# A change to a kernel

A Trainium2 kernel in raw Bass. Each change is traced through the code before it is run; then its result is given, and at the end why.

## The inputs

From the reference program:

~~~python
kernel_name = 'mk_flamingo_gated_d1_seqx_r8_543a25'
~~~

The reference program's inputs, by name, type and shape:

~~~text
x: float32 [128, 64, 128]
ctx_1024: float32 [128, 64, 128]
mask_BxSxS2_bk1: bool [128, 64, 64]
g_xattn: float32 [1]
g_ffn: float32 [1]
L0_xattn_Wq: float32 [128, 128]
L0_xattn_bq: float32 [128]
L0_xattn_Wk: float32 [128, 128]
L0_xattn_bk: float32 [128]
L0_xattn_Wv: float32 [128, 128]
L0_xattn_bv: float32 [128]
L0_ffn_gate_w: float32 [8, 128]
L0_ffn_w1: float32 [8, 128, 128]
L0_ffn_w2: float32 [8, 128, 128]
L0_ffn_w3: float32 [8, 128, 128]
L0_ffn_sw1: float32 [128, 128]
L0_ffn_sw2: float32 [128, 128]
L0_ffn_sw3: float32 [128, 128]
L0_ffn_expert_bias: float32 [8]
~~~

## The kernel

This version passes the check below. Parts that the changes do not touch are left out, as marked.

~~~python
from contextlib import ExitStack
import numpy as np
import concourse.bass as bass
from concourse import mybir
F32 = mybir.dt.float32
F32R = mybir.dt.float32r
U8 = mybir.dt.uint8
U32 = mybir.dt.uint32
I32 = mybir.dt.int32
ALU = mybir.AluOpType
ACT = mybir.ActivationFunctionType
X = mybir.AxisListType.X
P = 128
BATCHES, SEQ, DIM = 128, 64, 128
EXPERTS, TOP_K = 8, 2
TOKENS = BATCHES * SEQ
TILE = P
TILES = 4
GROUP = TILES * TILE
GROUPS = TOKENS // GROUP
ALL_TILES = GROUPS * TILES
PAIR = TILE // SEQ
EPS = 1e-5
SCALE = float(np.float32(1.0) / np.sqrt(np.float32(DIM)))
MASKED = -1e9
FAR = -3e38
PAIRS = EXPERTS * (EXPERTS - 1) // 2
REGION = TOKENS
RECORD = 264
X_AT, S_AT, Q_AT, ID_AT = DIM, 2 * DIM, 2 * DIM + 2, 2 * DIM + 4
# ... lines 31 to 37 stand in the diff
NOWHERE = TOKENS
ROUND = float(3 * 2 ** 22 * TILE)
WCOLS = 3 * DIM
# ... lines 41 to 62 stand in the diff
def slot_count(q):
    return sum(in_quad(k) for k in range(q % SLOTS, q + 1, SLOTS))
def build(nc, x, ctx_t, mask, w_qk, w_v, b_qk, bv_row, bias_row, gates, w_exp, w_sh, out):
    stack = ExitStack()
    with stack:
        def sb(name, shape, dt=F32):
            return stack.enter_context(nc.sbuf_tensor(name, shape, dt))
        def sem(name):
            return stack.enter_context(nc.semaphore(name))
        def ring(name, n, shape, dt=F32):
            whole = sb(name, [P, n] + shape, dt)
            return [whole[:, i] for i in range(n)]
        scratch = nc.dram_tensor("scratch", (PAIRS * REGION + TILE, RECORD), F32, kind="Internal").ap()
        heads = scratch[:PAIRS * REGION].rearrange("(c r) k -> r c k", c=PAIRS)
        rec = sb("rec", [P, ALL_TILES, RECORD])
        nT2 = ring("nT2", 2, [GROUP])
        w = sb("w", [P, EXPERTS, WCOLS])
# ... lines 80 to 84 left out
        bqk, bv, bv_hi, bv_parts = sb("bqk", [P, 2]), sb("bv", [2, DIM]), sb("bv_hi", [2, DIM], F32R), sb("bv_parts", [2, DIM], F32R)
        bias_all = sb("bias_all", [P, EXPERTS])
        gate_in, gate_t = sb("gate_in", [P, 2]), sb("gate_t", [P, 2])
# ... lines 88 to 96 stand in the diff
        first_of = sb("first_of", [P, 6])
        nowhere = sb("nowhere", [P, 4], U32)
        blank = sb("blank", [P, RECORD])
        masked = sb("masked", [P, TILES, SEQ])
        mask_sb = sb("mask_sb", [P, ALL_TILES, SEQ], U8)
        ctx_in = ring("ctx_in", 4, [GROUP])
        stats1, stats2, moments1, moments2 = (sb(n, [P, ALL_TILES, k]) for n, k in (("stats1", 6), ("stats2", 6), ("moments1", 2), ("moments2", 2)))
        var1, var2, rstd1, rstd2, nbias1, nbias2 = (sb(n, [P, ALL_TILES]) for n in ("var1", "var2", "rstd1", "rstd2", "nbias1", "nbias2"))
        nT = ring("nT", 2, [GROUP])
        kT, vals = ring("kT", 2, [GROUP]), ring("vals", 3, [TILES, DIM])
# ... lines 107 to 121 stand in the diff
        whole, tiles_of, ends, early_tiles = (sb(n, [P, PAIRS]) for n in ("whole", "tiles_of", "ends", "early_tiles"))
        le, own_cat, own_facts = sb("le", [P, PAIRS + 1]), sb("own_cat", [P, PAIRS]), sb("own_facts", [P, 5, PAIRS])
# ... lines 124 to 126 left out
        sh_th, sh_act, sh_T = sb("sh_th", [P, GROUP]), sb("sh_act", [P, GROUP]), ring("sh_T", 2, [GROUP])
        got = ring("got", SLOTS, [4, RECORD])
        gT = ring("gT", 3, [TILE])
        act, hid, hT = ring("act", 3, [2, DIM]), ring("hid", 3, [2, DIM]), ring("hT", 3, [2, TILE])
        y_sb = ring("y_sb", SLOTS, [4, DIM])
        banks = [stack.enter_context(nc.psum_tensor(f"bank{i}", [P, GROUP], F32)) for i in range(8)]
        nT_bank, k_bank, v_bank, s_bank, dT_bank, at_bank, n2_bank, side_bank = banks
        gate_ps, back_ps = n2_bank[:, :TILE], n2_bank[:, TILE:2 * TILE]
# ... lines 135 to 141 left out
        mask_in = [sem(f"mask_in{k}") for k in range(2)]
        ident_made, half_made, own_made, fill_made, ones_made, tri_made, iota_made, ids_made, nowhere_made, blank_made, heads_blank, restart_made = (
            sem(n) for n in ("ident_made", "half_made", "own_made", "fill_made", "ones_made", "tri_made", "iota_made",
                             "ids_made", "nowhere_made", "blank_made", "heads_blank", "restart_made"))
        tanh_g, gate_own_made, wsh2_made, wq_made, fold_done, fold_made, cast_made, count_made = (
            sem(n) for n in ("tanh_g", "gate_own_made", "wsh2_made", "wq_made", "fold_done", "fold_made", "cast_made",
                             "count_made"))
        stats1_made, moments1_made, var1_made, neg1_made, rstd1_made, nbias1_made, first_made, ahead_made = (
            sem(n) for n in ("stats1_made", "moments1_made", "var1_made", "neg1_made", "rstd1_made", "nbias1_made", "first_made", "ahead_made"))
        stats2_made, moments2_made, var2_made, neg2_made, rstd2_made, nbias2_made, rec_made = (
            sem(n) for n in ("stats2_made", "moments2_made", "var2_made", "neg2_made", "rstd2_made", "nbias2_made", "rec_made"))
        nT_done, nT_made, k_done, v_done, k_made, v_made = (
            sem(n) for n in ("nT_done", "nT_made", "k_done", "v_done", "k_made", "v_made"))
        scores_done, scores_made, max_made, exp_made, inv_made, scale_made, diag_made = (
# ... lines 156 to 163 stand in the diff
        sh_up_done, sh_gate_done, sh_th_made, sh_act_made, sh_T_made, sh_down_done, sh_out_made = (
            sem(n) for n in ("sh_up_done", "sh_gate_done", "sh_th_made", "sh_act_made", "sh_T_made", "sh_down_done", "sh_out_made"))
        got_in = [sem(f"got_in{i}") for i in range(SLOTS)]
        sent = [sem(f"sent{i}") for i in range(SLOTS)]
        ids_fixed, gT_done, gT_made, up_done, gate_done, act_made, hid_made, hT_done, hT_made, y_done, y_made = (
            sem(n) for n in ("ids_fixed", "gT_done", "gT_made", "up_done", "gate_done", "act_made", "hid_made", "hT_done", "hT_made",
                             "y_done", "y_made"))
        row_of = lambda g: rec[:, TILES * g:TILES * (g + 1), X_AT:X_AT + DIM]
        x_tiles = x.rearrange("(t p) d -> p t d", p=P)
        by_tile = lambda ap: ap[:, :].rearrange("p (t d) -> p t d", t=TILES)
        tile_at = lambda t: slice(t * TILE, (t + 1) * TILE)
        def sync(sp):
            def load_x(g):
                sp.dma_start(row_of(g), x_tiles[:, TILES * g:TILES * (g + 1), :]).then_inc(x_in[g], 16)
            def load_ctx(g):
                if g >= 4:
                    sp.wait_ge(k_done, g - 3)
                    sp.wait_ge(v_done, g - 3)
                sp.dma_start(ctx_in[g % 4], ctx_t[:, g * GROUP:(g + 1) * GROUP]).then_inc(ctx_come[g % 4], 16)
            regs = [sp.alloc_register(f"row{j}") for j in range(4)]
            def gather(q):
# ... lines 185 to 187 left out
                at = [sp.snap(r, min_val=0, max_val=PAIRS * REGION) for r in regs]
                for j in range(in_quad(q)):
                    sp.dma_start(got[q % SLOTS][:, j, :], scratch[bass.ds(at[j], TILE), :]).then_inc(got_in[q % SLOTS], 16)
            def load_mask(k, lo, hi):
                sp.dma_start(mask_sb[:, lo:hi, :], mask[:, lo:hi, :]).then_inc(mask_in[k], 16)
            load_x(0)
            sp.dma_start(wqk[:, :], w_qk).then_inc(qk_in, 16)
            load_ctx(0)
            sp.dma_start(wv[:, :], w_v).then_inc(v_in, 16)
            load_x(1)
            load_ctx(1)
            load_mask(0, 0, 2 * TILES)
            load_x(2)
            load_ctx(2)
            load_x(3)
            load_ctx(3)
            load_mask(1, 2 * TILES, ALL_TILES)
# ... lines 205 to 212 stand in the diff
            for g in range(9, GROUPS):
                load_ctx(g)
                if g == 10:
                    sp.dma_start(w[:, :, :], w_exp).then_inc(w_in, 16)
            for k, (lo, hi) in enumerate(PARTS):
                sp.wait_ge(table_made, TABLE_OPS[k + 1])
                sp.wait_ge(recs_stored[k], 16 * TILES * (EARLY_GROUPS, GROUPS - EARLY_GROUPS)[k])
                for q in range(lo // 4, hi // 4):
# ... lines 221 to 223 left out
        def tensor(pe):
            def attend(g):
# ... lines 226 to 230 left out
                    pe.wait_ge(sh_out_made, g - 2)
                for t in range(TILES):
# ... lines 233 to 239 stand in the diff
                    done = pe.transpose(nT_bank[:, tile_at(t)], rec[:, TILES * g + t, :DIM], ident[:, :])
                done.then_inc(nT_done, 1)
            def make_scores(g):
# ... lines 243 to 246 left out
                for t in range(TILES):
                    for b in range(PAIR):
                        at = slice(t * TILE + b * SEQ, t * TILE + (b + 1) * SEQ)
                        done = pe.matmul(s_bank[b * SEQ:(b + 1) * SEQ, t * SEQ:(t + 1) * SEQ], nT[g % 2][:, at], kT[g % 2][:, at],
                                         start=True, stop=True)
                done.then_inc(scores_done, 1)
# ... lines 253 to 261 left out
            def project_v(g):
# ... lines 263 to 269 left out
                pe.matmul(v_bank[:, :], ones_r[0:2, :], bv_parts[:, :].unsqueeze(1).to_broadcast([2, TILES, DIM]), start=True, stop=False)
                for t in range(TILES):
                    done = pe.matmul(v_bank[:, tile_at(t)], ctx_in[g % 4][:, tile_at(t)], wv[:, :], start=False, stop=(t == TILES - 1))
                done.then_inc(v_done, 1)
            def turn_probs(g):
# ... lines 275 to 277 left out
                for t in range(TILES):
                    done = pe.transpose(dT_bank[:, tile_at(t)], diag[g % 2][:, t, :], ident[:, :])
                done.then_inc(diagT_done, 1)
# ... lines 281 to 287 stand in the diff
            def make_gates(g):
                pe.wait_ge(nT2_made, g + 1)
                if g == 0:
                    pe.wait_ge(wsh_in, 16)
                for t in range(TILES):
                    done = pe.matmul(gate_ps[t * GATE_ROWS:(t + 1) * GATE_ROWS, :], wsh[:, 3 * DIM:], nT2[g % 2][:, tile_at(t)],
                                     start=True, stop=True)
                done.then_inc(gates_done, 1)
            def turn_gates(g):
# ... lines 297 to 303 stand in the diff
                    pe.wait_ge(cast_made, 2)
# ... lines 305 to 311 stand in the diff
                if k == 0:
                    pe.wait_ge(nT_made, GROUPS)
                pe.matmul(count_banks[k][:, 0:PAIRS], ones[:, :], running[:, :].bitcast(F32), start=True, stop=True).then_inc(counts_done, 1)
            def lay_table(k):
                n = PARTS[k][1] - PARTS[k][0]
                pe.wait_ge(table_made, TABLE_OPS[k] + 12)
                for j, column in enumerate((t_row[:, :], mine[:, 2:3], mine[:, 3:4])):
                    done = pe.matmul(count_banks[k][0:1, 64 + j * n:64 + (j + 1) * n], column, ident[:, :n], start=True, stop=True)
                if k:
                    pe.wait_ge(table_made, TABLE_OPS[k] + 14)
                    done = pe.matmul(count_banks[k][:, 64 + 3 * n:64 + 4 * n], low_bc[:, :], ident[:, :n], start=True, stop=True)
                done.then_inc(tabs_done, 1)
            def shared_up(g):
                pe.wait_ge(nT2_made, g + 1)
# ... lines 326 to 334 left out
            def shared_down(g):
# ... lines 336 to 341 left out
                for t in range(TILES):
                    done = pe.matmul(at_bank[:, tile_at(t)], sh_T[g % 2][:, tile_at(t)], wsh2[:, :], start=True, stop=True)
                done.then_inc(sh_down_done, 1)
            regs = [[pe.alloc_register(f"expert{k}_{j}") for j in range(4)] for k in range(2)]
            experts = {}
            def load_experts(i):
                pair = regs[i // 2 % 2]
                pe.load(pair, w_tab[0:1, i:i + 2, :].rearrange("o t e -> o (t e)"))
                for j in range(4):
                    experts[i + j // 2, j % 2] = pe.snap(pair[j], min_val=0, max_val=EXPERTS - 1)
            def turn_sorted(i):
# ... lines 353 to 359 stand in the diff
                pe.wait_ge(*(act_made, 2 * (i - 1)) if i >= 2 else ((sh_act_made, GROUPS), (exp_made, TILES * GROUPS))[i])
                for e in range(2):
# ... lines 362 to 367 left out
            def turn_hidden(i):
# ... lines 369 to 371 left out
                for e in range(2):
                    done = pe.transpose(hT_bank[:, tile_at(e)], hid[i % 3][:, e, :], ident[:, :])
                done.then_inc(hT_done, 1)
            def layer2(i):
                pe.wait_ge(hT_made, i + 1)
                pe.wait_ge(*(y_made, i) if i else (sh_out_made, GROUPS))
                for e in range(2):
                    done = pe.matmul(y_bank[:, :DIM], hT[i % 3][:, e, :], w[:, bass.ds(experts[i, e], 1), 2 * DIM:],
                                     start=(e == 0), stop=(e == 1))
                done.then_inc(y_done, 1)
# ... lines 382 to 386 left out
            for s in range(STEPS):
# ... lines 388 to 392 left out
                    turn_probs(s - 3)
                if 6 <= s:
# ... lines 395 to 404 stand in the diff
                    turn_again(s - 5)
                if 1 <= s <= GROUPS:
# ... lines 407 to 409 left out
                if 5 <= s < GROUPS + 5:
                    shared_up(s - 5)
                    make_gates(s - 5)
# ... lines 413 to 418 stand in the diff
            turn_sorted(1)
            for i in range(SORTED + 2):
# ... lines 421 to 427 left out
                    turn_sorted(i + 2)
                if 1 <= i <= SORTED:
# ... lines 430 to 440 stand in the diff
                ac.wait_ge(nbias1_made, g + 1)
                for t in range(TILES * g, TILES * (g + 1)):
                    ac.activation(rec[:, t, :DIM], rec[:, t, X_AT:X_AT + DIM], ACT.Identity, bias=nbias1[:, t:t + 1],
                                  scale=rstd1[:, t:t + 1]).then_inc(first_made, 1)
            def norm_again(g):
                ac.wait_ge(nbias2_made, g + 1)
                ac.wait_ge(nT_done, g + 1)
                for t in range(TILES * g, TILES * (g + 1)):
                    ac.activation(rec[:, t, :DIM], rec[:, t, X_AT:X_AT + DIM], ACT.Identity, bias=nbias2[:, t:t + 1],
                                  scale=rstd2[:, t:t + 1]).then_inc(rec_made, 1)
# ... lines 451 to 458 left out
            ac.dma_start(bias_all[:, :], bias_row.to_broadcast([P, EXPERTS])).then_inc(bias_in, 16)
            ac.wait_ge(gates_in, 16)
            ac.activation(gate_t[:, :], gate_in[:, :], ACT.Tanh).then_inc(tanh_g, 1)
            norm_first(0)
            ac.wait_ge(fold_done, 1)
            ac.activation(mT[:, :], at_bank[:, 0:DIM], ACT.Copy, scale=SCALE).then_inc(fold_made, 1)
            ac.activation(u_col[:, :], at_bank[:, DIM:DIM + 1], ACT.Copy, scale=SCALE).then_inc(fold_made, 1)
            ac.wait_ge(fold_made, 2)
            ac.wait_ge(ones_made, 1)
            norm_first(1)
            for s in range(1, STEPS):
                if 5 <= s < GROUPS + 5:
                    norm_again(s - 5)
# ... lines 472 to 479 stand in the diff
                    if g >= 2:
                        ac.wait_ge(scores_done, g - 1)
                    ac.activation(nT[g % 2], nT_bank[:, :], ACT.Identity, bias=ones[:, 0:1]).then_inc(nT_made, 1)
                if 2 <= s < GROUPS + 2:
# ... lines 484 to 488 left out
                    for t in range(TILES):
                        ac.activation(probs[g % 2][:, t, :], s_bank[:, t * SEQ:(t + 1) * SEQ], ACT.Exp, bias=neg_max[g % 2][:, t:t + 1],
# ... lines 491 to 501 left out
                if 1 <= s <= GROUPS:
# ... lines 503 to 506 left out
                    ac.activation(vals[g % 3], by_tile(v_bank), ACT.Copy).then_inc(v_made, 1)
                if 3 <= s < GROUPS + 3:
# ... lines 509 to 512 left out
                    ac.activation(diagT[g % 2], by_tile(dT_bank), ACT.Copy).then_inc(diagT_made, 1)
                if 5 <= s < GROUPS + 5:
                    g = s - 5
                    ac.wait_ge(sh_up_done, g + 1)
                    ac.activation(sh_th[:, :], up_banks[0][:, :], ACT.Tanh, scale=0.5).then_inc(sh_th_made, 1)
                    ac.wait_ge(gates_done, g + 1)
# ... lines 519 to 524 stand in the diff
                if i < SORTED:
                    for e in range(2):
# ... lines 527 to 529 left out
                        ac.activation(act[i % 3][:, e, :], up_banks[i % 2][:, tile_at(e)], ACT.Silu,
                                      scale=got[i // 4 % SLOTS][:, i % 4, S_AT + e:S_AT + e + 1]).then_inc(act_made, 1)
# ... lines 532 to 539 left out
        def vector(dve):
# ... lines 541 to 556 left out
            def row_scales(g):
                full = [P, TILES, PAIR]
# ... lines 559 to 563 left out
                dve.tensor_tensor(row_scale[g % 2], row_inv[g % 2].unsqueeze(2).to_broadcast(full),
                                  gate_own[:, :].unsqueeze(1).to_broadcast(full), ALU.mult).then_inc(scale_made, 1)
            def mask_scores(g):
                at = s_bank[:, :TILES * SEQ].rearrange("p (t k) -> p t k", t=TILES)
# ... lines 568 to 570 left out
                dve.copy_predicated(at, mask_sb[:, TILES * g:TILES * (g + 1), :], masked[:, :, :]).then_inc(scores_made, 1)
                dve.wait_ge(scores_made, g + 1)
                if g >= 2:
# ... lines 574 to 664 stand in the diff
                dve.wait_ge(counts_done, k + 1)
                dve.tensor_scalar(whole[:, :], count, up, ROUND, ALU.add, ALU.add).then_inc(table_made, 1)
                dve.tensor_scalar(facts[:, 0, :], count, float(-TILE), 0.0, ALU.add, ALU.max).then_inc(table_made, 1)
                dve.wait_ge(table_made, past + 1)
                dve.tensor_scalar(whole[:, :], whole[:, :], -ROUND, 1.0 / TILE, ALU.add, ALU.mult).then_inc(table_made, 1)
                dve.wait_ge(table_made, past + 3)
                if k:
                    dve.wait_ge(early_made, 3)
                    dve.tensor_tensor(tiles_of[:, :], whole[:, :], early_tiles[:, :], ALU.subtract).then_inc(table_made, 1)
                else:
                    dve.tensor_copy(tiles_of[:, :], whole[:, :]).then_inc(table_made, 1)
                dve.wait_ge(table_made, past + 4)
                dve.tensor_tensor_scan(ends[:, :], ones[:, :PAIRS], tiles_of[:, :], 0.0, ALU.mult, ALU.add).then_inc(table_made, 1)
# ... lines 678 to 680 left out
            def describe_tiles(k):
                past, full = TABLE_OPS[k], [P, 5, PAIRS]
# ... lines 683 to 699 left out
            def write_table(k):
                (lo, hi), n = PARTS[k], PARTS[k][1] - PARTS[k][0]
                at = lambda j, m: count_banks[k][0:1, 64 + j * n:64 + (j + m) * n]
                dve.wait_ge(tabs_done, k + 1)
                dve.tensor_scalar(row_tab[:, lo:hi], at(0, 1), float(PAIRS * REGION), None, ALU.add).then_inc(table_made, 1)
                dve.tensor_copy(w_tab[:, lo:hi, :], at(1, 2).rearrange("o (e t) -> o t e", e=2)).then_inc(table_made, 1)
                if k:
                    at = count_banks[k][:, 64 + 3 * n:64 + 4 * n]
                    dve.tensor_scalar(pad[:, lo:hi], at, rank_of, None, ALU.is_gt).then_inc(table_made, 1)
# ... lines 709 to 715 left out
            def note_categories():
                full = [P, PAIRS, 6]
                first, second = facts[:, 2, :], facts[:, 3, :]
# ... lines 719 to 779 left out
            dve.tensor_scalar(gate_own[:, :], own_half[:, :], gate_t[:, 0:1], None, ALU.mult).then_inc(gate_own_made, 1)
            dve.wait_ge(gate_own_made, 1)
            stats_first((1,))
            for s in range(1, STEPS):
                if 6 <= s:
                    shared_hidden(s - 6)
                if 4 <= s < GROUPS + 4:
                    g = s - 4
                    dve.wait_ge(attn_done, g + 1)
                    dve.tensor_tensor(row_of(g), row_of(g), by_tile(at_bank), ALU.add).then_inc(rows_made, 1)
                if 2 <= s < GROUPS + 2:
# ... lines 791 to 813 stand in the diff
                    note_early()
                if s < len(AHEAD):
                    stats_first(AHEAD[s])
                if s == 5:
                    dve.tensor_scalar(first_of[:, :], steps_of, -0.5, 7.5, ALU.mult, ALU.add).then_inc(count_made, 1)
# ... lines 819 to 827 stand in the diff
                        if i == EARLY:
                            dve.wait_ge(nowhere_made, 1)
                            dve.wait_ge(table_made, TABLE_OPS[2])
                        fix_ids(i // 4)
                    for e in range(2):
# ... lines 833 to 836 left out
                        dve.scalar_tensor_tensor(hid[i % 3][:, e, :], gate_banks[i % 2][:, tile_at(e)],
                                                 got[i // 4 % SLOTS][:, i % 4, Q_AT + e:Q_AT + e + 1], act[i % 3][:, e, :],
# ... lines 839 to 851 stand in the diff
                lo, hi = groups[0], groups[-1] + 1
                at = slice(TILES * lo, TILES * hi)
                pool.wait_ge(moments1_made, TILES * hi)
                pool.tensor_scalar(var1[:, at], moments1[:, at, 1], EPS, None, ALU.add).then_inc(var1_made, hi - lo)
                pool.tensor_scalar(nbias1[:, at], moments1[:, at, 0], -1.0, None, ALU.mult).then_inc(neg1_made, hi - lo)
                pool.wait_ge(var1_made, hi)
                pool.tensor_tensor(rstd1[:, at], var1[:, at], neg_half[:, :TILES * (hi - lo)], ALU.pow).then_inc(rstd1_made, hi - lo)
                pool.wait_ge(rstd1_made, hi)
                pool.wait_ge(neg1_made, hi)
                pool.tensor_tensor(nbias1[:, at], nbias1[:, at], rstd1[:, at], ALU.mult).then_inc(nbias1_made, hi - lo)
            def apply_first(g):
                pool.wait_ge(nbias1_made, g + 1)
                for t in range(TILES * g, TILES * (g + 1)):
                    pool.tensor_scalar(rec[:, t, :DIM], rec[:, t, X_AT:X_AT + DIM], rstd1[:, t:t + 1], nbias1[:, t:t + 1],
                                       ALU.mult, ALU.add).then_inc(ahead_made, 1)
            def invert_again(g):
                at = slice(TILES * g, TILES * (g + 1))
# ... lines 869 to 876 left out
            def spread_probs(g):
                full = [P, TILES, PAIR, SEQ]
# ... lines 879 to 907 left out
            pool.iota(counts_i[:, 0:8], [[-1, EXPERTS]], base=EXPERTS, channel_multiplier=0).then_inc(iota_made, 1)
            pool.iota(counts_i[:, 8:36], [[1, PAIRS]], base=0, channel_multiplier=0).then_inc(iota_made, 1)
            pool.iota(counts_i[:, 36:64], [[1, PAIRS]], base=1 - PAIRS, channel_multiplier=0).then_inc(iota_made, 1)
            pool.iota(counts_i[:, 64:65], [[1, 1]], base=0, channel_multiplier=1).then_inc(iota_made, 1)
            pool.iota(counts_i[:, 65:71], [[1, 6]], base=1, channel_multiplier=0).then_inc(iota_made, 1)
            pool.iota(counts_i[:, 71:72], [[1, 1]], base=0, channel_multiplier=-1).then_inc(iota_made, 1)
# ... lines 914 to 922 stand in the diff
            pool.iota(blank[:, ID_AT:ID_AT + 1].bitcast(U32), [[0, 1]], base=NOWHERE, channel_multiplier=0).then_inc(blank_made, 1)
            pool.iota(nowhere[:, :], [[0, 4]], base=NOWHERE, channel_multiplier=0).then_inc(nowhere_made, 1)
            pool.wait_ge(ids_made, 1)
            pool.iota(rec[:, :, ID_AT].bitcast(U32), [[TILE, ALL_TILES]], base=0, channel_multiplier=1).then_inc(ids_made, 1)
            pool.wait_ge(ids_made, 2)
            pool.wait_ge(blank_made, 2)
            for s in range(1, STEPS):
# ... lines 930 to 932 left out
                    spread_probs(s - 2)
                if 4 <= s < GROUPS + 4:
# ... lines 935 to 942 stand in the diff
                    pool.tensor_scalar(wsh2[:, :], wsh[:, 2 * DIM:3 * DIM], gate_t[:, 1:2], 0.5, ALU.mult, ALU.mult).then_inc(wsh2_made, 1)
                for b, t in SCATTERS[s][1]:
# ... lines 945 to 961 left out
def kernel(**inputs):
# ... lines 963 to 965 left out
    down = lambda w: w.transpose(2, 0, 1)
# ... lines 967 to 987 left out
~~~

## The check

Each version is built for the chip and then run in the instruction-level simulator with its race detector on. The run must end, and the outputs must be finite and agree with the reference within bounds. A version can fail by a data race, a semaphore race, a deadlock, NaN or inf, wrong values, a read of memory that it has not written, or a refusal by the build. The simulator fills memory that was never written with NaN and refuses most reads of bytes that still belong to an earlier tile.

## Change 1, to the kernel above

~~~diff
--- before.py
+++ after.py
@@ -31,7 +31,7 @@
 SLOTS = 6
 SORTED = TOKENS // TILE + PAIRS - 1
 QUADS = -(-SORTED // 4)
-EARLY_GROUPS = 12
+EARLY_GROUPS = 11
 EARLY = (EARLY_GROUPS * GROUP - PAIRS * (TILE - 1)) // TILE // 4 * 4
 PARTS = ((0, EARLY), (EARLY, 4 * QUADS))
 TABLE_OPS = (0, 14, 14 + 17)
@@ -41,22 +41,32 @@
 GATE_ROWS = 32
 SHARED_COLS = 3 * DIM + GATE_ROWS
 STEPS = GROUPS + 6
-AHEAD = [()] + [(2,), (3, 4), (5, 6), (7, 8), (9, 10), (11, 12), (13, 14), (15,)]
-BATCH = 2
-N = TILES * BATCH
-ROUTES = [2 * b + 7 for b in range(GROUPS // BATCH)]
-EARLY_ROUTES = EARLY_GROUPS // BATCH
-COUNT_STEP = ROUTES[EARLY_ROUTES - 1] + 2
-ROUTE_OPS, COUNTED, ROUTED = 28, 23, 28
+AHEAD = [(), (2, 3), (4, 5), (6, 7), (8, 9, 10), (11, 12, 13), (14, 15)]
+ON_POOL = 9
+ACT_NORMS = {1: (2,), 2: (3,), 3: (4,), 4: (5, 6), 5: (7, 8)}
+POOL_NORMS = {4: (9,), 5: (10, 11), 6: (12, 13), 7: (14, 15)}
+ROUTES = [(0, 1)] + [(g, g + 2) for g in range(1, GROUPS - 1, 2)] + [(GROUPS - 1, GROUPS)]
+LAST = len(ROUTES) - 1
+RANKED = {hi + 5: b for b, (lo, hi) in enumerate(ROUTES) if b < LAST}
+SECOND, WEIGHED, PLACED = ({s + k: b for s, b in RANKED.items()} for k in (1, 1, 2))
+SIZES = (TILES, 2 * TILES)
+MOST = 2 * TILES
+EARLY_ROUTES = [hi for lo, hi in ROUTES].index(EARLY_GROUPS) + 1
+COUNT_STEP = EARLY_GROUPS + 7
+ROUTE_OPS, COUNTED, ROUTED = 27, 22, 27
+def tiles_of_batch(b):
+    lo, hi = ROUTES[b]
+    return range(TILES * lo, TILES * hi)
 def scatter_plan():
     plan, ready = {}, []
     for s in range(STEPS):
         n = 4 if s < GROUPS + 4 else len(ready)
         a, ready = ready[:n], ready[n:]
-        ready += [(b, t) for b, ranked in enumerate(ROUTES) if ranked + 2 == s for t in range(N * b, N * (b + 1))]
+        if s in PLACED:
+            ready += [(PLACED[s], t) for t in tiles_of_batch(PLACED[s])]
         m = 0 if s < GROUPS + 2 else len(ready)
         plan[s], ready = (a, ready[:m]), ready[m:]
-    return plan, ready + [(b, t) for b, ranked in enumerate(ROUTES) if ranked + 2 >= STEPS for t in range(N * b, N * (b + 1))]
+    return plan, ready + [(b, t) for b, (lo, hi) in enumerate(ROUTES) if hi + 7 >= STEPS for t in tiles_of_batch(b)]
 SCATTERS, LAST_SCATTERS = scatter_plan()
 def in_quad(q):
     return min(4, SORTED - 4 * q)
@@ -88,9 +98,9 @@
         ident, ones = sb("ident", [P, P]), sb("ones", [P, P])
         minus = sb("minus", [P, P])
         ones_r, minus_r = sb("ones_r", [P, P], F32R), sb("minus_r", [P, P], F32R)
-        restart = sb("restart", [P, PAIRS * N])
+        restart = {n: sb(f"restart{n}", [P, PAIRS * n]) for n in SIZES}
         own_half, gate_own = sb("own_half", [P, PAIR]), sb("gate_own", [P, PAIR])
-        neg_half = sb("neg_half", [P, 2 * TILES])
+        neg_half = sb("neg_half", [P, 3 * TILES])
         counts_i, counts_f = sb("counts_i", [P, 80], I32), sb("counts_f", [P, 80])
         desc, cat_id, cat_low, rank_of, steps_of = (counts_f[:, 0:8], counts_f[:, 8:36], counts_f[:, 36:64],
                                                     counts_f[:, 64:65], counts_f[:, 65:71])
@@ -107,15 +117,15 @@
         probs, diag, diagT = ring("probs", 2, [TILES, SEQ]), ring("diag", 2, [TILES, TILE]), ring("diagT", 2, [TILES, TILE])
         neg_max, row_sum, row_inv = ring("neg_max", 2, [TILES]), ring("row_sum", 2, [TILES]), ring("row_inv", 2, [TILES])
         row_scale = ring("row_scale", 2, [TILES, PAIR])
-        th = sb("th", [P, ALL_TILES, EXPERTS])
+        sig = sb("sig", [P, ALL_TILES, EXPERTS])
         gates_T = sb("gates_T", [P, TILE])
-        sig, ranked, hot = sb("sig", [P, N, EXPERTS]), sb("ranked", [P, N, EXPERTS]), sb("hot", [P, N, EXPERTS])
-        top, w1st, w2nd = sb("top", [P, N]), sb("w1st", [P, N]), sb("w2nd", [P, N])
-        w_pair, hots = sb("w_pair", [P, N, 2]), sb("hots", [P, N, 2, EXPERTS])
-        cat = sb("cat", [P, N])
-        cat_hot, so_far = ring("cat_hot", 2, [PAIRS * N], F32R), ring("so_far", 2, [PAIRS * N], F32R)
-        taken = sb("taken", [P, PAIRS * N])
-        place = sb("place", [P, N])
+        ranked, hot = sb("ranked", [P, MOST, EXPERTS]), sb("hot", [P, MOST, EXPERTS])
+        top, w1st, w2nd = sb("top", [P, MOST]), sb("w1st", [P, MOST]), sb("w2nd", [P, MOST])
+        w_pair, hots = sb("w_pair", [P, MOST, 2]), sb("hots", [P, MOST, 2, EXPERTS])
+        cat = sb("cat", [P, MOST])
+        cat_hot, so_far = ring("cat_hot", 2, [PAIRS * MOST], F32R), ring("so_far", 2, [PAIRS * MOST], F32R)
+        taken = sb("taken", [P, PAIRS * MOST])
+        place = sb("place", [P, MOST])
         running = sb("running", [P, PAIRS], F32R)
         spot = sb("spot", [P, ALL_TILES], U32)
         first_le, facts = sb("first_le", [P, PAIRS, 6]), sb("facts", [P, 5, PAIRS])
@@ -156,8 +166,8 @@
             sem(n) for n in ("scores_done", "scores_made", "max_made", "exp_made", "inv_made", "scale_made", "diag_made"))
         diagT_done, diagT_made, attn_done, rows_made = (
             sem(n) for n in ("diagT_done", "diagT_made", "attn_done", "rows_made"))
-        nT2_done, nT2_made, gates_done, gates_made, back_done, th_made, route_made, pos_done = (
-            sem(n) for n in ("nT2_done", "nT2_made", "gates_done", "gates_made", "back_done", "th_made", "route_made", "pos_done"))
+        nT2_done, nT2_made, gates_done, gates_made, back_done, sig_made, route_made, pos_done = (
+            sem(n) for n in ("nT2_done", "nT2_made", "gates_done", "gates_made", "back_done", "sig_made", "route_made", "pos_done"))
         recs_stored = [sem(f"recs_stored{k}") for k in range(2)]
         counts_done, facts_made, early_made, tabs_done, table_made = (
             sem(n) for n in ("counts_done", "facts_made", "early_made", "tabs_done", "table_made"))
@@ -205,8 +215,10 @@
             sp.dma_start(wsh[:, :], w_sh).then_inc(wsh_in, 16)
             for g in range(4, GROUPS):
                 load_x(g)
-                if g >= 7 and g % 2:
-                    load_ctx((g + 1) // 2)
+                if g == 9:
+                    load_ctx(4)
+            for g in range(5, 9):
+                load_ctx(g)
             sp.wait_ge(blank_made, 2)
             sp.dma_start(heads[:TILE], blank[:, :].unsqueeze(1).to_broadcast([P, PAIRS, RECORD])).then_inc(heads_blank, 16)
             sp.dma_start(scratch[PAIRS * REGION:], blank[:, :]).then_inc(heads_blank, 16)
@@ -233,7 +245,7 @@
                     done = pe.matmul(at_bank[:, tile_at(t)], diagT[g % 2][:, t, :], vals[g % 3][:, t, :], start=True, stop=True)
                 done.then_inc(attn_done, 1)
             def turn_normed(g):
-                pe.wait_ge(*((first_made, TILES * (g + 1)) if g < 2 else (ahead_made, TILES * (g - 1))))
+                pe.wait_ge(*((first_made, TILES * (g + 1)) if g < ON_POOL else (ahead_made, TILES * (g + 1 - ON_POOL))))
                 if g:
                     pe.wait_ge(nT_made, g)
                 for t in range(TILES):
@@ -281,7 +293,7 @@
             def turn_again(g):
                 pe.wait_ge(rec_made, TILES * (g + 1))
                 if g:
-                    pe.wait_ge(th_made, g)
+                    pe.wait_ge(sig_made, g)
                 for t in range(TILES):
                     done = pe.transpose(n2_bank[:, tile_at(t)], rec[:, TILES * g + t, :DIM], ident[:, :])
                 done.then_inc(nT2_done, 1)
@@ -297,7 +309,8 @@
                 pe.wait_ge(gates_made, g + 1)
                 pe.transpose(back_ps, gates_T[:, :], ident[:, :]).then_inc(back_done, 1)
             def find_places(b):
-                by_cat = lambda ap: ap[:, :N * PAIRS].rearrange("p (c t) -> p c t", t=N)
+                n = len(tiles_of_batch(b))
+                by_cat = lambda ap: ap[:, :n * PAIRS].rearrange("p (c t) -> p c t", t=n)
                 at = by_cat(side_bank)
                 pe.wait_ge(route_made, ROUTE_OPS * b + COUNTED)
                 if b == 0:
@@ -305,7 +318,7 @@
                 done = pe.matmul(at, minus_r[:, :], by_cat(cat_hot[b % 2]), start=True, stop=False)
                 done = pe.matmul(at, ones_r[:, :], by_cat(so_far[b % 2]), start=False, stop=(b == 0))
                 if b:
-                    done = pe.matmul(at, ones_r[:, :], running[:, :].unsqueeze(2).to_broadcast([P, PAIRS, N]), start=False, stop=True)
+                    done = pe.matmul(at, ones_r[:, :], running[:, :].unsqueeze(2).to_broadcast([P, PAIRS, n]), start=False, stop=True)
                 done.then_inc(pos_done, 1)
             def count_records(k):
                 pe.wait_ge(route_made, ROUTE_OPS * (EARLY_ROUTES, len(ROUTES))[k])
@@ -353,7 +366,7 @@
                 q = i // 4
                 if i % 4 == 0:
                     pe.wait_ge(got_in[q % SLOTS], 16 * slot_count(q))
-                pe.wait_ge(*(gT_made, i) if i else (th_made, GROUPS))
+                pe.wait_ge(*(gT_made, i) if i else (sig_made, GROUPS))
                 pe.transpose(gT_bank[:, :TILE], got[q % SLOTS][:, i % 4, :DIM], ident[:, :]).then_inc(gT_done, 1)
             def layer1(i):
                 pe.wait_ge(gT_made, i + 1)
@@ -395,10 +408,8 @@
                     turn_gates(s - 6)
                 if 1 <= s <= GROUPS:
                     turn_normed(s - 1)
-                if s - 2 in ROUTES:
-                    find_places(ROUTES.index(s - 2))
-                if s == COUNT_STEP + 1:
-                    lay_table(0)
+                if s in PLACED:
+                    find_places(PLACED[s])
                 if 1 <= s <= GROUPS:
                     project_k(s - 1)
                 if 5 <= s < GROUPS + 5:
@@ -413,6 +424,8 @@
                     shared_gate(s - 5)
                 if s == COUNT_STEP:
                     count_records(0)
+                if s == COUNT_STEP + 1:
+                    lay_table(0)
             pe.wait_ge(table_made, TABLE_OPS[1])
             pe.wait_ge(w_in, 16)
             turn_sorted(0)
@@ -430,11 +443,13 @@
                     turn_hidden(i - 1)
                 if i >= 2:
                     layer2(i - 2)
-                if i == 2:
-                    find_places(len(ROUTES) - 1)
-                if i == 4:
+                if i == 1:
+                    find_places(LAST - 1)
+                if i == 5:
+                    find_places(LAST)
+                if i == 7:
                     count_records(1)
-                if i == 7:
+                if i == 10:
                     lay_table(1)
         def scalar(ac):
             def norm_first(g):
@@ -472,8 +487,8 @@
                 if 6 <= s:
                     g = s - 6
                     ac.wait_ge(back_done, g + 1)
-                    ac.activation(th[:, TILES * g:TILES * (g + 1), :],
-                                  back_ps.rearrange("p (t r) -> p t r", t=TILES)[:, :, :EXPERTS], ACT.Copy).then_inc(th_made, 1)
+                    ac.activation(sig[:, TILES * g:TILES * (g + 1), :],
+                                  back_ps.rearrange("p (t r) -> p t r", t=TILES)[:, :, :EXPERTS], ACT.Copy, bias=0.5, scale=0.5).then_inc(sig_made, 1)
                 if 1 <= s <= GROUPS:
                     g = s - 1
                     ac.wait_ge(nT_done, g + 1)
@@ -519,6 +534,8 @@
                     if g:
                         ac.wait_ge(back_done, g)
                     ac.activation(gates_T[:, :], gate_ps, ACT.Tanh, scale=0.5).then_inc(gates_made, 1)
+                for g in ACT_NORMS.get(s, ()):
+                    norm_first(g)
             copy_sorted(0)
             copy_sorted(1)
             for i in range(SORTED + 1):
@@ -574,91 +591,92 @@
                     dve.wait_ge(exp_made, TILES * (g - 1))
                 dve.tensor_reduce(neg_max[g % 2], at, X, ALU.max, negate=True).then_inc(max_made, 1)
             def rank_first(b):
-                past = ROUTE_OPS * b
-                full = [P, N, EXPERTS]
-                s_, r_, h_, top_ = sig[:, :, :], ranked[:, :, :], hot[:, :, :], top[:, :]
+                tiles, past = tiles_of_batch(b), ROUTE_OPS * b
+                n = len(tiles)
+                full = [P, n, EXPERTS]
+                r_, h_, top_ = ranked[:, :n, :], hot[:, :n, :], top[:, :n]
                 down = desc.unsqueeze(1).to_broadcast(full)
-                dve.wait_ge(th_made, BATCH * (b + 1))
+                dve.wait_ge(sig_made, ROUTES[b][1])
                 dve.wait_ge(bias_in, 16)
                 dve.wait_ge(count_made, 1)
-                dve.tensor_scalar(s_, th[:, N * b:N * (b + 1), :], 0.5, 0.5, ALU.mult, ALU.add).then_inc(route_made, 1)
+                dve.tensor_tensor(r_, sig[:, tiles[0]:tiles[0] + n, :], bias_all[:, :].unsqueeze(1).to_broadcast(full), ALU.add).then_inc(route_made, 1)
                 dve.wait_ge(route_made, past + 1)
-                dve.tensor_tensor(r_, s_, bias_all[:, :].unsqueeze(1).to_broadcast(full), ALU.add).then_inc(route_made, 1)
+                dve.reduce_max(top_, r_, X).then_inc(route_made, 1)
                 dve.wait_ge(route_made, past + 2)
+                dve.tensor_tensor(h_, r_, top_.unsqueeze(2).to_broadcast(full), ALU.is_equal).then_inc(route_made, 1)
+                dve.wait_ge(route_made, past + 3)
+                dve.tensor_tensor(h_, h_, down, ALU.mult).then_inc(route_made, 1)
+                dve.wait_ge(route_made, past + 4)
+                dve.reduce_max(w1st[:, :n], h_, X).then_inc(route_made, 1)
+                dve.wait_ge(route_made, past + 5)
+                dve.tensor_tensor(h_, down, w1st[:, :n].unsqueeze(2).to_broadcast(full), ALU.is_equal).then_inc(route_made, 1)
+            def rank_second(b):
+                n, past = len(tiles_of_batch(b)), ROUTE_OPS * b
+                full = [P, n, EXPERTS]
+                r_, h_, top_ = ranked[:, :n, :], hot[:, :n, :], top[:, :n]
+                down = desc.unsqueeze(1).to_broadcast(full)
+                dve.wait_ge(route_made, past + 6)
+                dve.scalar_tensor_tensor(r_, h_, FAR, r_, ALU.mult, ALU.add).then_inc(route_made, 1)
+                dve.wait_ge(route_made, past + 7)
                 dve.reduce_max(top_, r_, X).then_inc(route_made, 1)
-                dve.wait_ge(route_made, past + 3)
+                dve.wait_ge(route_made, past + 8)
                 dve.tensor_tensor(h_, r_, top_.unsqueeze(2).to_broadcast(full), ALU.is_equal).then_inc(route_made, 1)
-                dve.wait_ge(route_made, past + 4)
+                dve.wait_ge(route_made, past + 9)
                 dve.tensor_tensor(h_, h_, down, ALU.mult).then_inc(route_made, 1)
-                dve.wait_ge(route_made, past + 5)
-                dve.reduce_max(w1st[:, :], h_, X).then_inc(route_made, 1)
-                dve.wait_ge(route_made, past + 6)
-                dve.tensor_tensor(h_, down, w1st[:, :].unsqueeze(2).to_broadcast(full), ALU.is_equal).then_inc(route_made, 1)
-            def rank_second(b):
-                past = ROUTE_OPS * b
-                full = [P, N, EXPERTS]
-                r_, h_, top_ = ranked[:, :, :], hot[:, :, :], top[:, :]
-                down = desc.unsqueeze(1).to_broadcast(full)
-                dve.wait_ge(route_made, past + 7)
-                dve.scalar_tensor_tensor(r_, h_, FAR, r_, ALU.mult, ALU.add).then_inc(route_made, 1)
-                dve.wait_ge(route_made, past + 8)
-                dve.reduce_max(top_, r_, X).then_inc(route_made, 1)
-                dve.wait_ge(route_made, past + 9)
-                dve.tensor_tensor(h_, r_, top_.unsqueeze(2).to_broadcast(full), ALU.is_equal).then_inc(route_made, 1)
                 dve.wait_ge(route_made, past + 10)
-                dve.tensor_tensor(h_, h_, down, ALU.mult).then_inc(route_made, 1)
+                dve.reduce_max(w2nd[:, :n], h_, X).then_inc(route_made, 1)
+            def weigh_pair(b):
+                n, past = len(tiles_of_batch(b)), ROUTE_OPS * b
+                full = [P, n, 2, EXPERTS]
+                tiles = slice(tiles_of_batch(b)[0], tiles_of_batch(b)[0] + n)
+                pair, h_, cat_ = w_pair[:, :n, :], hots[:, :n], cat[:, :n]
                 dve.wait_ge(route_made, past + 11)
-                dve.reduce_max(w2nd[:, :], h_, X).then_inc(route_made, 1)
-            def weigh_pair(b):
-                past = ROUTE_OPS * b
-                full = [P, N, 2, EXPERTS]
-                tiles = slice(N * b, N * (b + 1))
-                dve.wait_ge(route_made, past + 12)
-                dve.tensor_tensor(w_pair[:, :, 0], w1st[:, :], w2nd[:, :], ALU.max).then_inc(route_made, 1)
-                dve.tensor_tensor(w_pair[:, :, 1], w1st[:, :], w2nd[:, :], ALU.min).then_inc(route_made, 1)
-                dve.wait_ge(route_made, past + 14)
-                dve.tensor_tensor(hots[:, :], desc.unsqueeze(1).unsqueeze(1).to_broadcast(full),
-                                  w_pair[:, :, :].unsqueeze(3).to_broadcast(full), ALU.is_equal).then_inc(route_made, 1)
-                dve.tensor_scalar(cat[:, :], w_pair[:, :, 0], -0.5, 1.5, ALU.mult, ALU.add).then_inc(route_made, 1)
-                dve.wait_ge(route_made, past + 16)
-                dve.tensor_tensor(hots[:, :], hots[:, :], sig[:, :, :].unsqueeze(2).to_broadcast(full), ALU.mult).then_inc(route_made, 1)
-                dve.tensor_tensor(cat[:, :], cat[:, :], w_pair[:, :, 0], ALU.mult).then_inc(route_made, 1)
-                dve.wait_ge(route_made, past + 18)
-                dve.reduce_sum(rec[:, tiles, S_AT:S_AT + 2], hots[:, :], X).then_inc(route_made, 1)
-                dve.tensor_tensor(cat[:, :], cat[:, :], w_pair[:, :, 1], ALU.subtract).then_inc(route_made, 1)
-                dve.wait_ge(route_made, past + 20)
+                dve.tensor_tensor(pair[:, :, 0], w1st[:, :n], w2nd[:, :n], ALU.max).then_inc(route_made, 1)
+                dve.tensor_tensor(pair[:, :, 1], w1st[:, :n], w2nd[:, :n], ALU.min).then_inc(route_made, 1)
+                dve.wait_ge(route_made, past + 13)
+                dve.tensor_tensor(h_, desc.unsqueeze(1).unsqueeze(1).to_broadcast(full),
+                                  pair.unsqueeze(3).to_broadcast(full), ALU.is_equal).then_inc(route_made, 1)
+                dve.tensor_scalar(cat_, pair[:, :, 0], -0.5, 1.5, ALU.mult, ALU.add).then_inc(route_made, 1)
+                dve.wait_ge(route_made, past + 15)
+                dve.tensor_tensor(h_, h_, sig[:, tiles, :].unsqueeze(2).to_broadcast(full), ALU.mult).then_inc(route_made, 1)
+                dve.tensor_tensor(cat_, cat_, pair[:, :, 0], ALU.mult).then_inc(route_made, 1)
+                dve.wait_ge(route_made, past + 17)
+                dve.reduce_sum(rec[:, tiles, S_AT:S_AT + 2], h_, X).then_inc(route_made, 1)
+                dve.tensor_tensor(cat_, cat_, pair[:, :, 1], ALU.subtract).then_inc(route_made, 1)
+                dve.wait_ge(route_made, past + 19)
                 dve.scalar_tensor_tensor(rec[:, tiles, Q_AT:Q_AT + 2], rec[:, tiles, S_AT:S_AT + 2], gate_t[:, 1:2],
                                          rec[:, tiles, S_AT:S_AT + 2], ALU.mult, ALU.mult).then_inc(route_made, 1)
             def count_pairs(b):
-                past = ROUTE_OPS * b
-                full = [P, PAIRS, N]
-                by_cat = lambda ap: ap[:, :].rearrange("p (c t) -> p c t", t=N)
-                dve.wait_ge(route_made, past + 20)
+                n, past = len(tiles_of_batch(b)), ROUTE_OPS * b
+                full = [P, PAIRS, n]
+                by_cat = lambda ap: ap[:, :n * PAIRS].rearrange("p (c t) -> p c t", t=n)
+                dve.wait_ge(route_made, past + 19)
                 if b >= 2:
                     dve.wait_ge(pos_done, b - 1)
                 dve.tensor_tensor(by_cat(cat_hot[b % 2]), cat_low.unsqueeze(2).to_broadcast(full),
-                                  cat[:, :].unsqueeze(1).to_broadcast(full), ALU.is_equal).then_inc(route_made, 1)
-                dve.wait_ge(route_made, past + 22)
+                                  cat[:, :n].unsqueeze(1).to_broadcast(full), ALU.is_equal).then_inc(route_made, 1)
+                dve.wait_ge(route_made, past + 21)
                 if b == 0:
-                    dve.wait_ge(restart_made, 2)
-                dve.tensor_tensor_scan(so_far[b % 2][:, :], restart[:, :], cat_hot[b % 2].bitcast(F32)[:, :], 0.0,
+                    dve.wait_ge(restart_made, 4)
+                dve.tensor_tensor_scan(so_far[b % 2][:, :n * PAIRS], restart[n][:, :], cat_hot[b % 2].bitcast(F32)[:, :n * PAIRS], 0.0,
                                        ALU.mult, ALU.add).then_inc(route_made, 1)
             def place_tokens(b):
-                past = ROUTE_OPS * b
-                last = so_far[b % 2].bitcast(F32)[:, :].rearrange("p (c t) -> p c t", t=N)[:, :, N - 1]
+                n, past = len(tiles_of_batch(b)), ROUTE_OPS * b
+                first, width, place_ = tiles_of_batch(b)[0], n * PAIRS, place[:, :n]
+                last = so_far[b % 2].bitcast(F32)[:, :width].rearrange("p (c t) -> p c t", t=n)[:, :, n - 1]
                 dve.wait_ge(pos_done, b + 1)
-                dve.tensor_tensor(taken[:, :], cat_hot[b % 2].bitcast(F32)[:, :], side_bank[:, :N * PAIRS],
+                dve.tensor_tensor(taken[:, :width], cat_hot[b % 2].bitcast(F32)[:, :width], side_bank[:, :width],
                                   ALU.mult).then_inc(route_made, 1)
                 if b:
                     dve.tensor_tensor(running[:, :], running[:, :].bitcast(F32), last, ALU.add).then_inc(route_made, 1)
                 else:
                     dve.tensor_copy(running[:, :], last).then_inc(route_made, 1)
-                dve.wait_ge(route_made, past + 24)
-                dve.reduce_sum(place[:, :], taken[:, :].rearrange("p (c t) -> p t c", t=N), X).then_inc(route_made, 1)
+                dve.wait_ge(route_made, past + 23)
+                dve.reduce_sum(place_, taken[:, :width].rearrange("p (c t) -> p t c", t=n), X).then_inc(route_made, 1)
+                dve.wait_ge(route_made, past + 25)
+                dve.scalar_tensor_tensor(place_, cat[:, :n], float(REGION), place_, ALU.mult, ALU.add).then_inc(route_made, 1)
                 dve.wait_ge(route_made, past + 26)
-                dve.scalar_tensor_tensor(place[:, :], cat[:, :], float(REGION), place[:, :], ALU.mult, ALU.add).then_inc(route_made, 1)
-                dve.wait_ge(route_made, past + 27)
-                dve.tensor_scalar(spot[:, N * b:N * (b + 1)], place[:, :], float((PAIRS - 1) * REGION), None, ALU.add).then_inc(route_made, 1)
+                dve.tensor_scalar(spot[:, first:first + n], place_, float((PAIRS - 1) * REGION), None, ALU.add).then_inc(route_made, 1)
             def count_tiles(k):
                 count, past = count_banks[k][:, 0:PAIRS], TABLE_OPS[k]
                 up = (TILE - 1) / 2 if k else -(TILE - 1) / 2
@@ -791,23 +809,23 @@
                     mask_scores(s - 2)
                 if GROUPS + 2 <= s < GROUPS + 4:
                     stats_again(s - 4)
-                if s - 2 in ROUTES:
-                    place_tokens(ROUTES.index(s - 2))
-                if s - 1 in ROUTES:
-                    rank_second(ROUTES.index(s - 1))
-                if s == COUNT_STEP + 1:
-                    write_table(0)
+                if s in PLACED:
+                    place_tokens(PLACED[s])
+                if s in SECOND:
+                    rank_second(SECOND[s])
                 if 2 <= s < GROUPS + 2:
                     row_scales(s - 2)
                 if 4 <= s < GROUPS + 2:
                     stats_again(s - 4)
                 if 6 <= s:
                     shared_result(s - 6)
-                if s - 1 in ROUTES:
-                    weigh_pair(ROUTES.index(s - 1))
-                    count_pairs(ROUTES.index(s - 1))
-                if s in ROUTES:
-                    rank_first(ROUTES.index(s))
+                if s == COUNT_STEP + 2:
+                    write_table(0)
+                if s in WEIGHED:
+                    weigh_pair(WEIGHED[s])
+                    count_pairs(WEIGHED[s])
+                if s in RANKED:
+                    rank_first(RANKED[s])
                 if s == COUNT_STEP:
                     count_tiles(0)
                     describe_tiles(0)
@@ -819,9 +837,6 @@
                     dve.wait_ge(count_made, 2)
                     dve.tensor_tensor(first_of[:, :], first_of[:, :], steps_of, ALU.mult).then_inc(count_made, 1)
                     note_categories()
-            rank_second(len(ROUTES) - 1)
-            weigh_pair(len(ROUTES) - 1)
-            count_pairs(len(ROUTES) - 1)
             for i in range(SORTED + 2):
                 if i < SORTED:
                     if i % 4 == 0 and i >= EARLY:
@@ -839,13 +854,22 @@
                                                  ALU.mult, ALU.mult).then_inc(hid_made, 1)
                 if i >= 2:
                     copy_result(i - 2)
+                if i == 0:
+                    rank_first(LAST)
+                if i == 1:
+                    place_tokens(LAST - 1)
+                    rank_second(LAST)
                 if i == 2:
-                    place_tokens(len(ROUTES) - 1)
-                if i == 4:
+                    weigh_pair(LAST)
+                if i == 3:
+                    count_pairs(LAST)
+                if i == 5:
+                    place_tokens(LAST)
+                if i == 7:
                     count_tiles(1)
-                if i == 5:
+                if i == 8:
                     describe_tiles(1)
-                if i == 7:
+                if i == 10:
                     write_table(1)
         def gpsimd(pool):
             def invert_first(groups):
@@ -914,9 +938,11 @@
             pool.wait_ge(half_made, 1)
             invert_first((0,))
             pool.memset(rec[:, :, ID_AT:], 0.0).then_inc(ids_made, 1)
-            pool.memset(restart[:, :], 1.0).then_inc(restart_made, 1)
-            pool.wait_ge(restart_made, 1)
-            pool.memset(restart[:, :].rearrange("p (c t) -> p c t", t=N)[:, :, 0], 0.0).then_inc(restart_made, 1)
+            for n in SIZES:
+                pool.memset(restart[n][:, :], 1.0).then_inc(restart_made, 1)
+            pool.wait_ge(restart_made, len(SIZES))
+            for n in SIZES:
+                pool.memset(restart[n][:, :].rearrange("p (c t) -> p c t", t=n)[:, :, 0], 0.0).then_inc(restart_made, 1)
             invert_first((1,))
             pool.memset(blank[:, :], 0.0).then_inc(blank_made, 1)
             pool.wait_ge(blank_made, 1)
@@ -935,8 +961,8 @@
                     invert_again(s - 4)
                 if s < len(AHEAD):
                     invert_first(AHEAD[s])
-                    for g in AHEAD[s]:
-                        apply_first(g)
+                for g in POOL_NORMS.get(s, ()):
+                    apply_first(g)
                 if s == 2:
                     pool.wait_ge(tanh_g, 1)
                     pool.wait_ge(wsh_in, 16)
~~~

### Trace

1. Hunks, in order.
 - Constants: `EARLY_GROUPS` goes from 12 to 11, so `EARLY` and `PARTS` move.
 - Plan: `AHEAD`, `ACT_NORMS`, `POOL_NORMS`; uneven `ROUTES`; `RANKED`/`SECOND`/`WEIGHED`/`PLACED`; `ROUTE_OPS` 27, `COUNTED` 22; `scatter_plan`.
 - Buffers: `restart` becomes two tiles, `neg_half` gets 12 columns, `th` becomes `sig`, and the batch buffers have `MOST` = 8 tiles.
 - Semaphore `th_made` becomes `sig_made`.
 - Sync: order of `load_ctx(4..8)`.
 - PE: `turn_normed` wait, `find_places` width, places of `find_places`, `lay_table`, `count_records`.
 - ACT: `sig` written with scale and bias; `norm_first` inside the step loop.
 - DVE: routing functions renumbered; last batches moved into the sorted loop.
 - Pool: two `restart` fills, `apply_first` from `POOL_NORMS`.

2. Constants by hand. GROUPS = 16, STEPS = 22, SORTED = 91, QUADS = 23. `EARLY` = (5632 − 3556)//128 = 16, so `PARTS` = ((0,16),(16,92)). For k=1, n = 76 and the last table column is 64 + 304 = 368, inside a 512-column bank.
 `ROUTES` = (0,1),(1,3),(3,5),(5,7),(7,9),(9,11),(11,13),(13,15),(15,16), nine batches, `LAST` = 8. `EARLY_ROUTES` = 6, and batches 0 to 5 cover exactly 11 groups. `COUNT_STEP` = 18.
 `RANKED` steps are 6,8,…,20 for b = 0..7. `SECOND` and `WEIGHED` are 7,…,21. `PLACED` is 8,…,22.

3. Does every placed step occur? The loop is `range(1, STEPS)`, up to 21. `PLACED[22]` = 7 falls outside, so batch 7 is placed in the tail: PE `find_places(LAST - 1)` at i=1 and DVE `place_tokens(LAST - 1)` at i=1. `LAST_SCATTERS` takes hi+7 >= 22, that is batches 7 and 8. Coverage is complete.

4. First norms: does `turn_normed` see all groups? ACT normalises 0, 1 before the loop, then 2, 3, 4, (5,6), (7,8) at steps 1 to 5. `first_made` reaches 36, matching `TILES * (g + 1)` for g = 8. Pool does 9 at step 4 and ends with 14, 15 at step 7; `ahead_made` reaches 28 = 4*(15+1−9). Each apply waits `nbias1_made, g + 1`; the matching `AHEAD` entries are inverted in the same or an earlier step (9 at step 4, 11 at step 5, 13 at step 6). ACT's second write of `rec[:, t, :DIM]` in `norm_again` waits `nT_done`, which follows both first writers. Closed.

5. `invert_first` on three groups reads `neg_half[:, :12]`, and the buffer now has 12 columns. Its fill is left out.

6. Sync order: `load_ctx(4)` between x loads 9 and 10 waits `k_done` and `v_done` at 1, from PE step 1, which needs only x group 0, context 0 and weights loaded earlier. `load_ctx(5..8)` waits counts 2 to 5; steps 2 to 5 need contexts 1 to 4, queued earlier. No cycle.

7. `sig`: ACT writes a group at step g+6, with scale 0.5 and bias 0.5 doing what the removed DVE op did. `rank_first(b)` waits `sig_made, ROUTES[b][1]`, so for b=3 seven groups, written at step 12, its own step. The PE back-transpose it needs stands earlier in that step. Closed.

8. `restart`: four increments on `restart_made`; the zeroing waits for 2 and DVE waits for 4. Pool zeroes each row's first element after both fills are complete. The widths of the scan agree: 28*4 and 28*8. Closed.

9. Count of `route_made` per batch. `rank_first` has 6 increments, `rank_second` 5 (11), `weigh_pair` 9 (20), `count_pairs` 2 (22), `place_tokens` 5 (27). `COUNTED` = 22 and `ROUTE_OPS` = 27 agree, and the inner waits past+1 … past+26 follow.

10. These waits use `past = 27*b`, so they presume batch b−1 has finished all 27 operations when batch b waits. In the loop: at step 8, `place_tokens(0)` precedes `rank_first(1)` in the DVE text; count 27 before it. Middle trip, step 14: `place_tokens(3)` brings 108, then `rank_first(4)` waits 109 after its first operation. At step 18 `place_tokens(5)` brings 162, then `rank_first(6)`, then `count_tiles(0)`; `count_records(0)` waits 27*6 = 162. Holds.

11. Does it hold at the tail? At step 20 `place_tokens(6)` brings 189 and `rank_first(7)` brings 195. At step 21 `rank_second(7)`, `weigh_pair(7)` and `count_pairs(7)` bring 189 + 22 = 211. The loop ends there, with the five operations of `place_tokens(7)` pending.
 The tail does `if i == 0: rank_first(LAST)`, before `if i == 1: place_tokens(LAST - 1)`. In `rank_first(8)`, past = 27*8 = 216. Its first `tensor_tensor` has no `route_made` wait and raises the count to 212. Next is `dve.wait_ge(route_made, past + 1)`, that is 217.

12. Can anything else raise 212 to 217? The printed increments of `route_made` are all in the five DVE routing functions; PE only waits on it. The missing five are in `place_tokens(7)`, later in the same DVE stream. VectorE's queue is strict FIFO by the Trainium skill's page "TensorE: Matmul & The Clock Gate", so the stream does not pass the wait. `pos_done` for batch 7 may arrive (PE needs 27*7 + 22 = 211, satisfied), but that does not unblock DVE. Vector stops for good, and PE then lacks hidden activations.

13. Remaining places: is an earlier fault possible? `write_table(0)` moved to step 20, after `place_tokens(6)`, while `find_places(6)` writes `side_bank` in step 20. If `count_banks[0]` were `side_bank` this would clash, but its definition is left out. The `nT_made, GROUPS` wait in `count_records(0)` points to the transpose bank instead, whose last use by `turn_normed` is step 16. Nothing printed shows a fault there. `cat_hot` and `so_far` are guarded by `pos_done, b - 1` as two slots require.

14. Weighing: the wait for 217 against a reachable 212 depends on program order alone, so it is met on every schedule. Other suspicions closed or rest on lines left out. The forecast is that the Vector engine waits for ever in `rank_first(LAST)` and the run deadlocks.

Verdict before the run: it deadlocks (chance of passing: 3 in 100).

### Result

The version deadlocked.

~~~text
DeadlockException: Deadlock detected!
simulate(): machine quiescent with 11 timeline(s) still parked — deadlock:
  Core 0: DVE waits for an instruction of its own.
  Core 0: DVE is stuck at I-8386 (TensorReduce, kernel.py:604): route_made (Sem188) is 212 and must be >= 217. DVE I-8386 (TensorReduce, kernel.py:604) would add 1, but DVE is stuck at it; 30 more instructions would add to it.
  Core 0: PE is stuck at I-2067 (EventSemaphore, just before kernel.py:386): hid_made (Sem222) is 2 and must be >= 4. DVE I-8397 (TensorScalarPtr, kernel.py:852) would add 1, but comes 6 instructions after I-8386, where DVE is stuck; 179 more instructions would add to it.
  Core 0: PL is stuck at I-11676 (RegisterMove, just before kernel.py:913): route_made (Sem188) is 212 and must be >= 216. DVE I-8386 (TensorReduce, kernel.py:604) would add 1, but DVE is stuck at it; 30 more instructions would add to it.
  Core 0: SP is stuck at I-236 (EventSemaphore, just before kernel.py:197): table_made (Sem196) is 14 and must be >= 31. DVE I-8507 (Te
~~~

## Trying a fix

Step 11 found this fault. The message's 212 and 217 for DVE at `route_made` are its numbers, and Pool's 216 is the full count of batch 7. `rank_first(LAST)` has to follow `place_tokens(LAST - 1)`, as every earlier batch does.

~~~diff
--- before.py
+++ after.py
@@ -855,8 +855,7 @@
                 if i >= 2:
                     copy_result(i - 2)
-                if i == 0:
-                    rank_first(LAST)
                 if i == 1:
                     place_tokens(LAST - 1)
+                    rank_first(LAST)
                     rank_second(LAST)
                 if i == 2:
~~~

At i=1 `place_tokens(LAST - 1)` raises 211 to 216, so `rank_first(LAST)` meets 217 and ends at 222, which `rank_second(LAST)` needs. PE's stop at i=2 shows that `find_places(LAST - 1)` at i=1 needs nothing later from DVE. Batch 8 keeps its later places. The risk is a fault in the second table, `count_banks` or the last scatters, which the deadlock hid and partly left-out lines decide. Chance of passing: 85 in 100.

The patched version passed the check.

The run confirms that moving `rank_first(LAST)` behind `place_tokens(LAST - 1)` at i = 1 ends the deadlock, with PE's `find_places(LAST - 1)` left at i = 1; the patched version was not run on a chip. It cures the fault without a new wait. It gives up only the chance to rank the last batch one trip earlier. The hidden fault feared for the second table and the last scatters did not appear.

## Why change 1 failed

The rule comes from the code: the thresholds from `past` count all 27 operations of every earlier batch, so batches must issue in order wherever one batch's last phase meets the next one's first.

Before the change the step loop kept that order: `ROUTES` ended at 21, so `place_tokens(6)` preceded `rank_first(7)` in step 21, and only batch 7 crossed into the tail.

A chip would hang too: the Trainium skill makes VectorE strict FIFO, and the increments of `route_made` still outstanding are batch 8's remaining 26 and batch 7's five, all in the DVE stream at or behind the stuck instruction.

The trace in hindsight. The forecast was right. Steps 11 and 12 decided it, and their counts hold. Step 4 is false at "13 at step 6": `AHEAD` inverts 13 at step 5, and only its `apply_first` comes at step 6. Step 13 is false at "moved to step 20": the old `COUNT_STEP` was 17 + 2 = 19 and `write_table(0)` ran at 20 already, so only its place within the step moved. Step 5 rests on a left-out fill, and step 13's reading of `count_banks` is a guess from left-out lines. The patched version passed with both as they were, which shows no fault there but does not confirm the guessed bank.

To carry over. When a software-pipelined loop is re-batched and its last batches spill into a tail, recount a cumulative semaphore at the tail's first wait, and check that, where one engine issues both, every earlier batch's last phase precedes the next batch's first wait on that semaphore or increment of it.
